# A change to a kernel

A Trainium2 kernel in Tile for eight cores. Each change is traced through the code before it is run; then its result is given, and at the end why.

## The inputs

From the reference program:

~~~python
kernel_name = 'mk_audio_tower_d1_tok_audfeat768_r4_4eade9'
~~~

The reference program's inputs, by name, type and shape, before any split over the cores:

~~~text
x: bfloat16 [128, 125, 192]
L0_tok_gamma: bfloat16 [192]
L0_tok_beta: bfloat16 [192]
L0_tok_w: bfloat16 [192]
L0_tok_b: bfloat16 [1]
L0_attn_w_qkv: bfloat16 [192, 2304]
L0_attn_w_out: bfloat16 [768, 192]
L0_attn_b_out: bfloat16 [192]
L0_ffn_shared_gate: bfloat16 [192, 384]
L0_ffn_shared_up: bfloat16 [192, 384]
L0_ffn_shared_down: bfloat16 [384, 192]
L0_ffn_routed_gate: bfloat16 [3, 192, 384]
L0_ffn_routed_up: bfloat16 [3, 192, 384]
L0_ffn_routed_down: bfloat16 [3, 384, 192]
L0_ffn_router_w: bfloat16 [192, 3]
L0_ffn_routing_bias: bfloat16 [3]
~~~

## The kernel

This version passes the check below.

~~~python
import numpy as np
import ml_dtypes
from contextlib import ExitStack
import concourse.bass as bass
import concourse.tile as tile
from concourse import mybir
BF = mybir.dt.bfloat16
F32 = mybir.dt.float32
I32 = mybir.dt.int32
ACT = mybir.ActivationFunctionType
ALU = mybir.AluOpType
AX = mybir.AxisListType
ET = mybir.EngineType
NB, NT, KP, D = 16, 125, 87, 192
H, DH, E, I = 12, 64, 3, 384
HP = H // 2
INNER = H * DH
GB = 4
NG = NB // GB
GT = GB * KP
CH = 116
NCH = GT // CH
EPS = 1e-5
BIG = 1e26
TAB = "exp_and_others"
TAB0 = "natural_log_exp_and_others"
def input_shard_spec():
    return {"x": (("core_a", "core_b", "hbm"), None, None)}
def kernel(tc, ins, outs):
    nc = tc.nc
    out = outs[0]
    x = ins["x"]
    ident_np = np.eye(128, dtype=np.float32).astype(ml_dtypes.bfloat16)
    iota_np = np.broadcast_to(np.arange(KP, dtype=np.float32), (128, KP)).astype(ml_dtypes.bfloat16)
    cb_np = np.concatenate([ident_np, iota_np], axis=1)
    tri_np = np.where(np.arange(NT)[None, :] < np.arange(128)[:, None], -1e-30, 0.0).astype(np.float32)
    cb_d = nc.inline_tensor(np.ascontiguousarray(cb_np), name="cbf")
    tri_d = nc.inline_tensor(tri_np, name="ctri")
    with ExitStack() as es:
        cp = es.enter_context(tc.sbuf_pool(name="const", bufs=1))
        wk = es.enter_context(tc.sbuf_pool(name="work", bufs=2))
        pp = es.enter_context(tc.psum_pool(name="ps", bufs=8))
        es.enter_context(tc.manual_schedule(engines={ET.PE, ET.Activation, ET.DVE, ET.Pool}))
        TT = nc.vector.tensor_tensor
        STT = nc.vector.scalar_tensor_tensor
        TS = nc.vector.tensor_scalar
        MM = nc.tensor.matmul
        def ps(dtype=F32):
            return pp.tile([128, 512 if dtype == F32 else 1024], dtype, name="bank", tag="bank")
        dma = nc.sync.dma_start
        cb = cp.tile([128, 128 + KP], BF, name="cb")
        tri = cp.tile([128, NT], F32, name="tri")
        x_sb = cp.tile([128, NB, D], BF, name="x_sb")
        gb = cp.tile([128, 3, D], BF, name="gb")
        b0 = cp.tile([128, 1], BF, name="b0")
        xv = x[:, :, :].rearrange("b n d -> n b d")
        def load_x(g):
            dma(out=x_sb[:NT, g * GB:(g + 1) * GB, :], in_=xv[:, g * GB:(g + 1) * GB, :])
        load_x(0)
        dma(out=gb[:, 0, :], in_=ins["L0_tok_gamma"][:].partition_broadcast(128))
        dma(out=gb[:, 1, :], in_=ins["L0_tok_w"][:].partition_broadcast(128))
        dma(out=cb[:, :], in_=cb_d[:, :])
        dma(out=tri[:, :], in_=tri_d[:, :])
        dma(out=gb[:, 2, :], in_=ins["L0_tok_beta"][:].partition_broadcast(128))
        dma(out=b0[:, :], in_=ins["L0_tok_b"][:].partition_broadcast(128))
        wqkv = cp.tile([128, 2, 3 * INNER], BF, name="wqkv")
        dma(out=wqkv[:, 0, :], in_=ins["L0_attn_w_qkv"][0:128, :])
        dma(out=wqkv[64:128, 1, :], in_=ins["L0_attn_w_qkv"][128:192, :])
        load_x(1)
        load_x(2)
        load_x(3)
        ident = cb[:, 0:128]
        iota = cb[:, 128:128 + KP]
        dma(out=x_sb[NT:NT + 1, :, :], in_=ins["L0_attn_b_out"][:].partition_broadcast(NB).unsqueeze(0))
        wo = cp.tile([128, HP, D], BF, name="wo")
        dma(out=wo[:, :, :], in_=ins["L0_attn_w_out"][:, :].rearrange("(a p) d -> p a d", p=128))
        rw = cp.tile([128, 3, E], BF, name="rw")
        rwd = ins["L0_ffn_router_w"]
        dma(out=rw[:, 0, :], in_=rwd[0:128, :])
        dma(out=rw[0:64, 1, :], in_=rwd[128:192, :])
        dma(out=rw[64:128, 1, :], in_=rwd[0:64, :])
        dma(out=rw[:, 2, :], in_=rwd[64:192, :])
        rb = cp.tile([128, E], BF, name="rb")
        dma(out=rb[:, :], in_=ins["L0_ffn_routing_bias"][:].partition_broadcast(128))
        wgu = cp.tile([128, 2, 2, 4, I], BF, name="wgu")
        for j, nm in enumerate(("gate", "up")):
            s = ins["L0_ffn_shared_" + nm]
            r = ins["L0_ffn_routed_" + nm]
            dma(out=wgu[:, 0, j, 0, :], in_=s[0:128, :])
            dma(out=wgu[0:64, 1, j, 0, :], in_=s[128:192, :])
            dma(out=wgu[:, 0, j, 1:4, :], in_=r[:, 0:128, :].rearrange("e k i -> k e i"))
            dma(out=wgu[0:64, 1, j, 1:4, :], in_=r[:, 128:192, :].rearrange("e k i -> k e i"))
        wd = cp.tile([128, 4, 3, D], BF, name="wd")
        dma(out=wd[:, 0, :, :], in_=ins["L0_ffn_shared_down"][:, :].rearrange("(a p) d -> p a d", p=128))
        dma(out=wd[:, 1:4, :, :].rearrange("p e a d -> p (e a) d"),
            in_=ins["L0_ffn_routed_down"][:, :, :].rearrange("e (a p) d -> p (e a) d", p=128))
        ones = cp.tile([128, 1], BF, name="ones")
        P = cp.tile([128, NB, 2 * CH + KP], BF, name="P")
        V1 = [cp.tile([128, GB, H, DH + 1], BF, name=f"V{i}") for i in range(2)]
        zz = cp.tile([128, NB, 2, H], F32, name="zz")
        fl = cp.tile([128, 1], F32, name="fl")
        epst = cp.tile([128, 1], F32, name="epst")
        nc.gpsimd.memset(epst[:, :], EPS)
        mhalf = cp.tile([128, GB], F32, name="mhalf")
        nmr = cp.tile([128, GB], F32, name="nmr")
        nc.gpsimd.memset(mhalf[:, :], -0.5)
        nc.gpsimd.memset(P[96:128, 0:GB, CH:CH + KP], 1.0)
        nc.vector.memset(wqkv[0:64, 1, :], 0.0)
        nc.vector.memset(V1[0][:, :, :, DH:], 1.0)
        nc.vector.memset(P[:, :, 0:CH], 0.0)
        nc.gpsimd.memset(P[96:128, GB:2 * GB, CH:CH + KP], 1.0)
        nc.gpsimd.memset(V1[1][:, :, :, DH:], 1.0)
        nc.gpsimd.memset(ones[:, :], 1.0)
        nc.gpsimd.memset(fl[:, :], 0.0)
        nc.gpsimd.memset(P[:, 0:GB, CH + KP:], 0.0)
        nc.gpsimd.memset(P[96:128, 2 * GB:, CH:CH + KP], 1.0)
        def fills():
            nc.gpsimd.memset(P[:, GB:, CH + KP:], 0.0)
            nc.gpsimd.memset(wgu[64:128, 1, :, :, :].bitcast(F32), 0.0)
            nc.gpsimd.tensor_scalar(out=wd[:].rearrange("p e a d -> p (e a d)"),
                                    in0=wd[:].rearrange("p e a d -> p (e a d)"), scalar1=0.5, scalar2=None, op0=ALU.mult)
        nc.scalar.preload_act_table_set(TAB0)
        gw = cp.tile([128, D], F32, name="gw")
        junk = cp.tile([128, 2, D], F32, name="junk")
        gsum = cp.tile([128, 1], F32, name="gsum")
        bsum = cp.tile([128, 1], F32, name="bsum")
        csum = cp.tile([128, 1], F32, name="csum")
        xn = cp.tile([128, NB, D], BF, name="xn")
        rank = cp.tile([128, NB], F32, name="rank")
        sc = cp.tile([128, NB], F32, name="sc")
        rstd = cp.tile([128, NB], F32, name="rstd")
        mv = cp.tile([128, NB, 2], F32, name="mv")
        G = [dict() for _ in range(NG)]
        def rsqrt(o, var, tmp):
            nc.gpsimd.tensor_scalar(out=tmp, in0=var, scalar1=EPS, scalar2=None, op0=ALU.add)
            nc.gpsimd.tensor_tensor(out=o, in0=tmp, in1=mhalf[:o.shape[0], 0:o.shape[1]], op=ALU.pow)
        ticks = [0]
        due = {}
        def defer(d, f):
            due.setdefault(ticks[0] + d, []).append(f)
        def run(fs):
            for f in fs:
                ticks[0] += 1
                for q in due.pop(ticks[0], []):
                    q()
                f()
        def flush():
            while due:
                ticks[0] += 1
                for q in due.pop(ticks[0], []):
                    q()
        def sel_a(g):
            bs = range(g * GB, (g + 1) * GB)
            gs = slice(g * GB, (g + 1) * GB)
            n = NT
            dot = wk.tile([128, GB], F32, name="dot")
            st = wk.tile([128, GB, 6], F32, name="st")
            t = wk.tile([128, 6, GB], F32, name="tsm")
            s3 = wk.tile([128, 3, GB], BF, name="s3")
            G[g]["s3"] = s3
            mean, var = mv[:n, gs, 0], mv[:n, gs, 1]
            for i, b in enumerate(bs):
                nc.vector.bn_stats(out=st[:n, i, :], in_=x_sb[:n, b, :])
                if i > 0:
                    nc.vector.bn_aggr(out=mv[:n, b - 1, :], in_=st[:n, i - 1, :])
            if g == 0:
                STT(out=gw[:], in0=gb[:, 0, :], scalar=1.0, in1=gb[:, 1, :], op0=ALU.mult, op1=ALU.mult, accum_out=gsum[:])
            nc.vector.bn_aggr(out=mv[:n, bs[-1], :], in_=st[:n, GB - 1, :])
            if g == 0:
                nc.scalar.activation(out=t[:n, 5], in_=var, func=ACT.Ln, bias=epst[:n, 0:1])
                nc.scalar.activation(out=t[:n, 0], in_=t[:n, 5], func=ACT.Exp, scale=-0.5)
                nc.scalar.preload_act_table_set(TAB)
            else:
                TS(out=t[:n, 5], in0=var, scalar1=EPS, scalar2=None, op0=ALU.add)
                ib = wk.tile([128, GB], I32, name="ib")
                TS(out=ib[:n], in0=t[:n, 5].bitcast(I32), scalar1=1, scalar2=None, op0=ALU.arith_shift_right)
                TS(out=t[:n, 0].bitcast(I32), in0=ib[:n], scalar1=-1, scalar2=0x5f375a86, op0=ALU.mult, op1=ALU.add)
                for _ in range(2):
                    TT(out=t[:n, 1], in0=t[:n, 0], in1=t[:n, 0], op=ALU.mult)
                    STT(out=t[:n, 2], in0=t[:n, 1], scalar=-0.5, in1=t[:n, 5], op0=ALU.mult, op1=ALU.mult)
                    STT(out=t[:n, 0], in0=t[:n, 2], scalar=1.5, in1=t[:n, 0], op0=ALU.add, op1=ALU.mult)
            for i, b in enumerate(bs):
                STT(out=junk[:n, i % 2], in0=x_sb[:n, b, :], scalar=1.0, in1=gw[:n], op0=ALU.mult, op1=ALU.mult,
                    accum_out=dot[:n, i:i + 1])
                if g == 0 and i == 0:
                    TS(out=gsum[:], in0=gsum[:], scalar1=-1.0, scalar2=None, op0=ALU.mult)
            def rest():
                TT(out=t[:n, 1], in0=t[:n, 0], in1=t[:n, 0], op=ALU.mult)
                STT(out=t[:n, 2], in0=var, scalar=EPS, in1=t[:n, 1], op0=ALU.add, op1=ALU.mult)
                TS(out=t[:n, 2], in0=t[:n, 2], scalar1=-0.5, scalar2=1.5, op0=ALU.mult, op1=ALU.add)
                TT(out=rstd[:n, gs], in0=t[:n, 0], in1=t[:n, 2], op=ALU.mult)
                STT(out=t[:n, 3], in0=mean, scalar=gsum[:n, 0:1], in1=dot[:n, :], op0=ALU.mult, op1=ALU.add)
                if g == 0:
                    STT(out=nmr[:n], in0=mean, scalar=-1.0, in1=rstd[:n, gs], op0=ALU.mult, op1=ALU.mult)
                    STT(out=junk[:, 0], in0=gb[:, 2, :], scalar=1.0, in1=gb[:, 1, :], op0=ALU.mult, op1=ALU.mult,
                        accum_out=bsum[:])
                    TT(out=csum[:], in0=bsum[:], in1=b0[:], op=ALU.add)
                TT(out=t[:n, 4], in0=t[:n, 3], in1=rstd[:n, gs], op=ALU.mult)
                TS(out=sc[:n, gs], in0=t[:n, 4], scalar1=csum[:n, 0:1], scalar2=None, op0=ALU.add)
                nc.vector.tensor_copy(out=s3[:n, 0], in_=sc[:n, gs])
                TT(out=t[:n, 5], in0=sc[:n, gs], in1=s3[:n, 0], op=ALU.subtract)
                nc.vector.tensor_copy(out=s3[:n, 1], in_=t[:n, 5])
                TT(out=s3[:n, 2], in0=t[:n, 5], in1=s3[:n, 1], op=ALU.subtract)
                for i, b in enumerate(bs):
                    if g == 0:
                        nc.scalar.activation(out=xn[:n, b, :], in_=x_sb[:n, b, :], func=ACT.Identity,
                                             scale=rstd[:n, b:b + 1], bias=nmr[:n, i:i + 1])
                    else:
                        nc.gpsimd.tensor_scalar(out=xn[:n, b, :], in0=x_sb[:n, b, :], scalar1=mv[:n, b, 0:1],
                                                scalar2=rstd[:n, b:b + 1], op0=ALU.subtract, op1=ALU.mult)
            rest()
        def sel_b(g):
            bs = range(g * GB, (g + 1) * GB)
            n = NT
            s3 = G[g]["s3"]
            srow = ps()
            for i, b in enumerate(bs):
                for k in range(3):
                    MM(srow[:n, i * n:(i + 1) * n], lhsT=s3[:n, k, i:i + 1].to_broadcast([n, n]),
                       rhs=ident[:n, :n], start=(k == 0), stop=(k == 2))
            jk = wk.tile([128, NT], BF, name="jk")
            for i, b in enumerate(bs):
                STT(out=jk[:n], in0=srow[:n, i * n:(i + 1) * n], scalar=sc[:n, b:b + 1], in1=tri[:n],
                    op0=ALU.subtract, op1=ALU.is_gt, accum_out=rank[:n, b:b + 1])
                TS(out=P[:n, b, CH:CH + KP], in0=iota[:n], scalar1=rank[:n, b:b + 1], scalar2=None, op0=ALU.is_equal)
        def sel_c(g):
            n = NT
            G[g]["xnT"] = xnT = wk.tile([128, 2, GT], BF, name="xnT")
            for k in range(2):
                gx = ps()
                for i in range(GB):
                    b = g * GB + i
                    MM(gx[:, i * KP:(i + 1) * KP], lhsT=xn[:n, b, k * 64:k * 64 + 128], rhs=P[:n, b, CH:CH + KP],
                       start=True, stop=True)
                if k == 0 or g > 0:
                    nc.scalar.copy(out=xnT[:, k, :], in_=gx[:, 0:GT])
                else:
                    nc.vector.tensor_copy(out=xnT[:, k, :], in_=gx[:, 0:GT])
        def alloc_qkv(g):
            G[g]["qT"] = wk.tile([128, HP, GT], BF, name="qT")
            G[g]["kT"] = wk.tile([128, HP, GT], BF, name="kT")
            G[g]["oT"] = wk.tile([128, HP, GT], BF, name="oT")
        def qk_unit(g, p):
            xnT = G[g]["xnT"]
            for j in range(2):
                t = ps()
                e0 = j * INNER + p * 128
                for k in range(2):
                    MM(t[:, 0:GT], lhsT=wqkv[:, k, e0:e0 + 128], rhs=xnT[:, k, :], start=(k == 0), stop=(k == 1))
                if j == 0:
                    nc.scalar.copy(out=G[g]["qT"][:, p, :], in_=t[:, 0:GT])
                else:
                    (nc.scalar.copy if p % 2 else nc.vector.tensor_copy)(out=G[g]["kT"][:, p, :], in_=t[:, 0:GT])
        def v_unit(g, b):
            xnT = G[g]["xnT"]
            bs = slice(b * KP, (b + 1) * KP)
            for j in range(2):
                t = ps()
                e0 = 2 * INNER + j * 384
                for k in range(2):
                    MM(t[:KP, 0:384], lhsT=xnT[:, k, bs], rhs=wqkv[:, k, e0:e0 + 384], start=(k == 0), stop=(k == 1))
                nc.scalar.copy(out=V1[g % 2][:KP, b, j * 6:(j + 1) * 6, 0:DH],
                               in_=t[:KP, 0:384].rearrange("p (h d) -> p h d", h=6))
        def qkv_units(g):
            alloc_qkv(g)
            return [lambda p=p: qk_unit(g, p) for p in range(HP)] + [lambda b=b: v_unit(g, b) for b in range(GB)]
        def at_r(g, u, mx=False):
            qT, kT = G[g]["qT"], G[g]["kT"]
            b, hf = divmod(u, 2)
            bs = slice(b * KP, (b + 1) * KP)
            w = 3 * KP
            def scores(T, a, bb, start):
                for j in range(3):
                    for par in range(2):
                        r = slice(par * 64, par * 64 + 64)
                        MM(T[par][:KP, j * KP:(j + 1) * KP], lhsT=a[r, hf * 3 + j, bs], rhs=bb[r, hf * 3 + j, bs],
                           start=start, stop=True, skip_group_check=not start)
            if mx:
                S = [ps(), ps()]
                scores(S, qT, kT, True)
                nm = wk.tile([128, 2, 3], BF, name="nm", bufs=1)
                for par in range(2):
                    nc.vector.tensor_reduce(out=nm[:KP, par], in_=S[par][:KP, 0:w].rearrange("p (j m) -> p j m", j=3),
                                            axis=AX.X, op=ALU.max, negate=True)
            T = [ps(), ps()]
            if mx:
                for par in range(2):
                    for j in range(3):
                        MM(T[par][:KP, j * KP:(j + 1) * KP], lhsT=nm[:KP, par, j:j + 1].to_broadcast([KP, KP]),
                           rhs=ident[:KP, :KP], start=(j == 0), stop=False, skip_group_check=True)
            scores(T, kT, qT, not mx)
            at = wk.tile([128, 2, w], BF, name="at", bufs=4)
            for par in range(2):
                nc.scalar.activation(out=at[:KP, par, :], in_=T[par][:KP, 0:w], func=ACT.Exp, scale=DH ** -0.5)
            G[g]["at", u] = at
        def at_c(g, u):
            at = G[g]["at", u]
            b, hf = divmod(u, 2)
            O = ps()
            for j in range(3):
                for par in range(2):
                    i = 2 * j + par
                    MM(O[:KP, i * (DH + 1):(i + 1) * (DH + 1)], lhsT=at[:KP, par, j * KP:(j + 1) * KP],
                       rhs=V1[g % 2][:KP, b, hf * 6 + i, :], start=True, stop=True)
            if hf == 0:
                G[g]["o", b] = wk.tile([128, H, DH], BF, name="o", bufs=3)
            Ov = O[:KP, 0:6 * (DH + 1)].rearrange("p (h d) -> p h d", h=6)
            hs = slice(hf * 6, hf * 6 + 6)
            z = zz[:KP, g * GB + b, :, hs]
            nc.vector.tensor_copy(out=z[:, 0], in_=Ov[:, :, DH])
            nc.vector.reciprocal(out=z[:, 1], in_=z[:, 0])
            TT(out=G[g]["o", b][:KP, hs, :], in0=Ov[:, :, 0:DH], in1=z[:, 1].unsqueeze(2).to_broadcast([KP, 6, DH]), op=ALU.mult)
        def at_x(g, b):
            o = G[g]["o", b]
            tp = ps(BF)
            for p in range(HP):
                nc.tensor.transpose(tp[:, p * 88:p * 88 + KP], in_=o[:KP, 2 * p:2 * p + 2, :].rearrange("p h d -> p (h d)"),
                                    identity=ident[:KP, :KP])
            nc.scalar.copy(out=G[g]["oT"][:, :, b * KP:(b + 1) * KP], in_=tp[:, 0:HP * 88].rearrange("p (a n) -> p a n", a=HP)[:, :, 0:KP])
        def alloc_ffn(g):
            G[g]["h"] = wk.tile([128, NCH, D], F32, name="h")
            G[g]["hn"] = wk.tile([128, NCH, 2 * D], BF, name="hn", bufs=1)
            G[g]["hnT"] = wk.tile([128, 3, GT], BF, name="hnT")
            G[g]["lp"] = None
        def wout(g, c):
            n = CH
            hp = ps()
            hs = hp[:n, 0:D]
            t0 = g * GT + c * CH
            bl = list(range(t0 // KP, (t0 + CH - 1) // KP + 1))
            for i, b in enumerate(bl):
                o = CH + t0 - b * KP
                MM(hs, lhsT=P[:NT + 1, b, o:o + CH], rhs=x_sb[:NT + 1, b, :], start=(i == 0), stop=False)
            for p in range(HP):
                MM(hs, lhsT=G[g]["oT"][:, p, c * CH:(c + 1) * CH], rhs=wo[:, p, :], start=False, stop=(p == HP - 1))
            st = wk.tile([128, 6], F32, name="st2")
            nc.vector.bn_stats(out=st[:n, :], in_=hs)
            nc.scalar.copy(out=G[g]["h"][:n, c, :], in_=hs)
            m2 = wk.tile([128, 4], F32, name="m2", bufs=3)
            nc.vector.bn_aggr(out=m2[:n, 0:2], in_=st[:n, :])
            rsqrt(m2[:n, 2:3], m2[:n, 1:2], m2[:n, 3:4])
            G[g]["m2", c] = m2
        def ln_a(g, c):
            n = CH
            h, m2 = G[g]["h"], G[g]["m2", c]
            hf = wk.tile([128, D], F32, name="hf", bufs=3)
            TS(out=hf[:n, :], in0=h[:n, c, :], scalar1=m2[:n, 0:1], scalar2=m2[:n, 2:3], op0=ALU.subtract, op1=ALU.mult)
            G[g]["hf", c] = hf
        def ln_b(g, c):
            n = CH
            hn, hf = G[g]["hn"], G[g]["hf", c]
            nc.scalar.copy(out=hn[:n, c, 0:D], in_=hf[:n])
            nc.gpsimd.tensor_tensor(out=hn[:n, c, D:], in0=hf[:n], in1=hn[:n, c, 0:D], op=ALU.subtract)
        def tr(g, c):
            n = CH
            hn, hnT = G[g]["hn"], G[g]["hnT"]
            tp = ps(BF)
            for k in range(3):
                nc.tensor.transpose(tp[:, k * CH:(k + 1) * CH], in_=hn[:n, c, k * 128:(k + 1) * 128], identity=ident[:n, :n])
            nc.scalar.copy(out=hnT[:, :, c * CH:(c + 1) * CH], in_=tp[:, 0:3 * CH].rearrange("p (k n) -> p k n", k=3))
        def router(g):
            n = CH
            hnT = G[g]["hnT"]
            lp = ps()
            for c in range(NCH):
                for k in range(3):
                    MM(lp[:n, c * E:(c + 1) * E], lhsT=hnT[:, k, c * CH:(c + 1) * CH], rhs=rw[:, k, :],
                       start=(k == 0), stop=(k == 2))
            r = wk.tile([128, 4, NCH, E], F32, name="r")
            m = wk.tile([128, 2, NCH, 1], F32, name="m")
            TT(out=r[:n, 0], in0=lp[:n, 0:NCH * E].rearrange("p (c e) -> p c e", c=NCH),
               in1=rb[:n].unsqueeze(1).to_broadcast([n, NCH, E]), op=ALU.add)
            nc.scalar.activation(out=r[:n, 1], in_=r[:n, 0], func=ACT.Exp, scale=-1.0)
            G[g]["cw"] = cw = wk.tile([128, NCH, E], F32, name="cw")
            def rest():
                TS(out=r[:n, 1], in0=r[:n, 1], scalar1=1.0, scalar2=None, op0=ALU.add)
                nc.vector.reciprocal(out=r[:n, 0], in_=r[:n, 1])
                nc.vector.tensor_reduce(out=m[:n, 0], in_=r[:n, 0], axis=AX.X, op=ALU.min)
                TT(out=r[:n, 1], in0=r[:n, 0], in1=m[:n, 0].to_broadcast([n, NCH, E]), op=ALU.not_equal)
                TT(out=m[:n, 1], in0=r[:n, 1, :, 1:2], in1=r[:n, 1, :, 2:3], op=ALU.mult)
                kp = r[:n, 2]
                TS(out=kp[:, :, 0:1], in0=m[:n, 1], scalar1=-1.0, scalar2=1.0, op0=ALU.mult, op1=ALU.add)
                STT(out=kp[:, :, 1:2], in0=m[:n, 1], scalar=1.0, in1=r[:n, 1, :, 2:3], op0=ALU.add, op1=ALU.subtract)
                nc.vector.tensor_copy(out=kp[:, :, 2:3], in_=r[:n, 1, :, 2:3])
                TT(out=r[:n, 1], in0=kp, in1=r[:n, 0], op=ALU.mult)
                nc.vector.tensor_reduce(out=m[:n, 0], in_=r[:n, 1], axis=AX.X, op=ALU.add)
                nc.vector.reciprocal(out=m[:n, 1], in_=m[:n, 0])
                TT(out=cw[:n], in0=r[:n, 1], in1=m[:n, 1].to_broadcast([n, NCH, E]), op=ALU.mult)
            defer(1, rest)
        def gu_units(g):
            G[g]["hT"] = hT = wk.tile([128, 4, 3, GT], BF, name="hT")
            hnT = G[g]["hnT"]
            def unit(e, it):
                q = []
                for j in range(2):
                    q.append(ps())
                    for k in range(2):
                        MM(q[j][:, 0:GT], lhsT=wgu[:, k, j, e, it * 128:(it + 1) * 128], rhs=hnT[:, k, :],
                           start=(k == 0), stop=(k == 1))
                th = wk.tile([128, GT], F32, name="th", bufs=3)
                sg = wk.tile([128, GT], BF, name="sg", bufs=3)
                nc.scalar.activation(out=th[:], in_=q[0][:, 0:GT], func=ACT.Tanh, scale=0.5)
                pool = (e * 3 + it) % 3 > 0
                if pool:
                    us = wk.tile([128, GT], BF, name="us", bufs=3)
                    nc.scalar.copy(out=us[:], in_=q[1][:, 0:GT])
                def rest():
                    STT(out=sg[:], in0=th[:], scalar=1.0, in1=q[0][:, 0:GT], op0=ALU.add, op1=ALU.mult)
                    if pool:
                        TT(out=hT[:, e, it, :], in0=us[:], in1=sg[:], op=ALU.mult)
                    else:
                        TT(out=hT[:, e, it, :], in0=q[1][:, 0:GT], in1=sg[:], op=ALU.mult)
                defer(1, rest)
            return [lambda e=e, it=it: unit(e, it) for e in range(4) for it in range(3)]
        def dn_units(g, last=False):
            hT, h, cw = G[g]["hT"], G[g]["h"], G[g]["cw"]
            n = CH
            y = wk.tile([128, NCH, D + 2], BF, name="y")
            def unit(c):
                dn = [ps(), ps()]
                for e in range(4):
                    for it in range(3):
                        MM(dn[e // 2][:n, (e % 2) * D:(e % 2 + 1) * D], lhsT=hT[:, e, it, c * CH:(c + 1) * CH],
                           rhs=wd[:, e, it, :], start=(it == 0), stop=(it == 2))
                a = wk.tile([128, D], F32, name="a")
                TT(out=a[:n], in0=dn[0][:n, 0:D], in1=h[:n, c, :], op=ALU.add)
                for e in range(1, 4):
                    STT(out=(y[:n, c, 0:D] if e == 3 else a[:n]), in0=dn[e // 2][:n, (e % 2) * D:(e % 2 + 1) * D],
                        scalar=cw[:n, c, e - 1:e], in1=a[:n], op0=ALU.mult, op1=ALU.add)
            us = [lambda c=c: unit(c) for c in range(NCH)]
            if last:
                return send3(g, y, us)
            return us + [lambda: send(g, y)]
        def flag(y):
            am = wk.tile([128, 1], F32, name="am", bufs=1)
            nc.vector.tensor_reduce(out=am[:KP], in_=zz[:KP].rearrange("p b a h -> p (b a h)"), axis=AX.X, op=ALU.max)
            TS(out=fl[:KP], in0=am[:KP], scalar1=BIG, scalar2=0.0, op0=ALU.is_lt, op1=ALU.is_equal)
            nc.vector.tensor_copy(out=y[:CH, 0, D:], in_=fl[:CH].to_broadcast([CH, 2]))
        ov = out[:, :, :].rearrange("b k d -> (b k) d").rearrange("(r g c p) d -> g c p r d", r=8, g=NG, c=NCH)
        def send(g, y):
            ev = [wk.tile([128, 8, D + 2], BF, name=f"ev{c}") for c in range(NCH)]
            es2 = ExitStack()
            cc = es2.enter_context(tc.collective(replica_groups=[list(range(8))],
                                                 shared_outs=[e[:CH, :, 0:D] for e in ev], sems=1))
            (recv,) = cc.sems
            inc = 0
            for c in range(NCH):
                inc += cc.remote_dma_broadcast_einops(ev[c][:CH, :, 0:D], y[:CH, c, 0:D], remote_sem=recv,
                                                      repeat="R p f -> S p R f")
            def rest():
                cc.wait_inc(recv, inc, acquire=[e[:CH, :, 0:D] for e in ev])
                es2.close()
                for c in range(NCH):
                    dma(out=ov[g, c], in_=ev[c][:CH, :, 0:D])
            defer(5, rest)
        def send3(g, y, us):
            ev = G[g]["ev"] = [wk.tile([128, 8, D + 2], BF, name=f"ev{c}") for c in range(NCH)]
            es2 = ExitStack()
            w = [D + 2, D, D]
            cc = []
            def first():
                flag(y)
                cc.append(es2.enter_context(tc.collective(replica_groups=[list(range(8))],
                                                          shared_outs=[ev[c][:CH, :, 0:w[c]] for c in range(NCH)], sems=NCH)))
            def one(c):
                us[c]()
                cc[0].remote_dma_broadcast_einops(ev[c][:CH, :, 0:w[c]], y[:CH, c, 0:w[c]], remote_sem=cc[0].sems[c],
                                                  repeat="R p f -> S p R f")
            def last():
                for c in range(NCH):
                    cc[0].wait_inc(cc[0].sems[c], 16, acquire=[ev[c][:CH, :, 0:w[c]]])
                    dma(out=ov[g, c], in_=ev[c][:CH, :, 0:D])
                es2.close()
            return [first] + [lambda c=c: one(c) for c in range(NCH)] + [last]
        def tail_steps(g, mx=False):
            alloc_ffn(g)
            R = lambda u: at_r(g, u, mx)
            C = lambda u: at_c(g, u)
            X = lambda b: at_x(g, b)
            W = lambda c: wout(g, c)
            A = lambda c: ln_a(g, c)
            B = lambda c: ln_b(g, c)
            Tr = lambda c: tr(g, c)
            seq = [
                (R, 0, R, 1), (C, 0, R, 2), (C, 1, R, 3), (C, 2, R, 4), (X, 0, C, 3, R, 5), (C, 4, R, 6),
                (X, 1, C, 5, R, 7), (W, 0, C, 6), (X, 2, C, 7), (A, 0, W, 1), (B, 0, X, 3), (A, 1),
                (B, 1, Tr, 0, W, 2), (), (Tr, 1, A, 2), (B, 2), (), (Tr, 2), (lambda _: router(g), 0)]
            def step(st):
                for i in range(0, len(st), 2):
                    st[i](st[i + 1])
            return [lambda st=st: step(st) for st in seq]
        def merge(a, b):
            na, nb = len(a), len(b)
            j = 0
            r = []
            for i, f in enumerate(a):
                r.append(f)
                while j < nb and (j + 1) * na <= (i + 1) * nb:
                    r.append(b[j])
                    j += 1
            return r + b[j:]
        sel_a(0)
        sel_b(0)
        sel_c(0)
        q0 = qkv_units(0)
        run([lambda: sel_a(1)] + q0[:7] + [lambda: (sel_b(1), fills())] + q0[7:] + [lambda: sel_c(1)])
        for g in range(NG):
            pre = [lambda: sel_a(g + 2)] if g + 2 < NG else []
            mid = [lambda: sel_b(g + 2)] if g + 2 < NG else []
            post = [lambda: sel_c(g + 2)] if g + 2 < NG else []
            gu = gu_units(g - 1) if g > 0 else []
            dn = dn_units(g - 1) if g > 0 else []
            qk = qkv_units(g + 1) if g + 1 < NG else [lambda: None] * 4
            fill = gu[:3] + pre + gu[3:] + qk[:3] + dn + mid + qk[3:] + post
            run(merge(tail_steps(g), fill))
        run(gu_units(NG - 1) + [lambda: None])
        run(dn_units(NG - 1, True))
        flush()
        bp = ps()
        MM(bp[:1, 0:8], lhsT=ones[:CH, 0:1], rhs=G[NG - 1]["ev"][0][:CH, :, D:D + 1].rearrange("p r o -> p (r o)"),
           start=True, stop=True)
        bad = cp.tile([1, 1], mybir.dt.int32, name="bad")
        nbf = cp.tile([1, 1], F32, name="nbf")
        nc.vector.tensor_reduce(out=nbf[:], in_=bp[:1, 0:8], axis=AX.X, op=ALU.add)
        nc.vector.tensor_copy(out=bad[:], in_=nbf[:])
        nbad = nc.values_load(bad[:1, :1], min_val=0, max_val=8 * 128)
        with tc.If(nbad > 0):
            for g in range(NG):
                sel_c(g)
                for stage in (qkv_units, lambda g: tail_steps(g, True), gu_units, dn_units):
                    run(stage(g))
                    flush()
~~~

## The check

Each version is built for the chip and then run in the instruction-level simulator with its race detector on. The run must end, and the outputs must be finite and agree with the reference within bounds. A version can fail by a data race, a semaphore race, a deadlock, NaN or inf, wrong values, a read of memory that it has not written, or a refusal by the build. The simulator fills memory that was never written with NaN and refuses most reads of bytes that still belong to an earlier tile. Tile gives a tile its slot at its first write; tiles of one tag take their slots in the order in which the code first writes them, while other ready work may be reordered; a deadlock over slots is found when the kernel is built. The race detector takes semaphore waits and drains, with what follows from them, as order. Queue order serves between TensorE's matmuls and transposes, except in the row-tile case below; on another engine it does not order a compute instruction's write after an earlier compute instruction's read, whatever the distance. It also counts as data races, when nothing orders them, two engines on one PSUM bank and 32-partition quadrant, reads included; two matmuls from different row tiles of one tiling mode into one bank and quadrant; and two Pool instructions in which different Q7 cores both read or both write the same 16 partitions, the cores being counted from each operand's start partition. A wait on an engine's compute instruction covers its earlier compute instructions. Most reads of SBUF or PSUM bytes last written under another tensor's name are refused, padding included.

## Change 1, to the kernel above

~~~diff
--- before.py
+++ after.py
@@ -63,10 +63,10 @@
         dma(out=tri[:, :], in_=tri_d[:, :])
         dma(out=gb[:, 2, :], in_=ins["L0_tok_beta"][:].partition_broadcast(128))
         dma(out=b0[:, :], in_=ins["L0_tok_b"][:].partition_broadcast(128))
+        load_x(1)
         wqkv = cp.tile([128, 2, 3 * INNER], BF, name="wqkv")
         dma(out=wqkv[:, 0, :], in_=ins["L0_attn_w_qkv"][0:128, :])
         dma(out=wqkv[64:128, 1, :], in_=ins["L0_attn_w_qkv"][128:192, :])
-        load_x(1)
         load_x(2)
         load_x(3)
         ident = cb[:, 0:128]
@@ -97,12 +97,13 @@
         ones = cp.tile([128, 1], BF, name="ones")
         P = cp.tile([128, NB, 2 * CH + KP], BF, name="P")
         V1 = [cp.tile([128, GB, H, DH + 1], BF, name=f"V{i}") for i in range(2)]
-        zz = cp.tile([128, NB, 2, H], F32, name="zz")
+        zz = cp.tile([128, NB, H], F32, name="zz")
+        am = cp.tile([128, 4], F32, name="am")
         fl = cp.tile([128, 1], F32, name="fl")
         epst = cp.tile([128, 1], F32, name="epst")
         nc.gpsimd.memset(epst[:, :], EPS)
         mhalf = cp.tile([128, GB], F32, name="mhalf")
-        nmr = cp.tile([128, GB], F32, name="nmr")
+        nmr = cp.tile([128, NB], F32, name="nmr")
         nc.gpsimd.memset(mhalf[:, :], -0.5)
         nc.gpsimd.memset(P[96:128, 0:GB, CH:CH + KP], 1.0)
         nc.vector.memset(wqkv[0:64, 1, :], 0.0)
@@ -117,8 +118,6 @@
         def fills():
             nc.gpsimd.memset(P[:, GB:, CH + KP:], 0.0)
             nc.gpsimd.memset(wgu[64:128, 1, :, :, :].bitcast(F32), 0.0)
-            nc.gpsimd.tensor_scalar(out=wd[:].rearrange("p e a d -> p (e a d)"),
-                                    in0=wd[:].rearrange("p e a d -> p (e a d)"), scalar1=0.5, scalar2=None, op0=ALU.mult)
         nc.scalar.preload_act_table_set(TAB0)
         gw = cp.tile([128, D], F32, name="gw")
         junk = cp.tile([128, 2, D], F32, name="junk")
@@ -144,71 +143,113 @@
                 for q in due.pop(ticks[0], []):
                     q()
                 f()
+        def chain(fs, first=1, per=1):
+            for i, f in enumerate(fs):
+                defer(first + i // per, f)
         def flush():
             while due:
                 ticks[0] += 1
                 for q in due.pop(ticks[0], []):
                     q()
-        def sel_a(g):
+        def sel_a(g, per=1):
             bs = range(g * GB, (g + 1) * GB)
             gs = slice(g * GB, (g + 1) * GB)
             n = NT
             dot = wk.tile([128, GB], F32, name="dot")
             st = wk.tile([128, GB, 6], F32, name="st")
             t = wk.tile([128, 6, GB], F32, name="tsm")
+            ib = wk.tile([128, GB], I32, name="ib")
             s3 = wk.tile([128, 3, GB], BF, name="s3")
             G[g]["s3"] = s3
             mean, var = mv[:n, gs, 0], mv[:n, gs, 1]
-            for i, b in enumerate(bs):
-                nc.vector.bn_stats(out=st[:n, i, :], in_=x_sb[:n, b, :])
-                if i > 0:
-                    nc.vector.bn_aggr(out=mv[:n, b - 1, :], in_=st[:n, i - 1, :])
-            if g == 0:
-                STT(out=gw[:], in0=gb[:, 0, :], scalar=1.0, in1=gb[:, 1, :], op0=ALU.mult, op1=ALU.mult, accum_out=gsum[:])
-            nc.vector.bn_aggr(out=mv[:n, bs[-1], :], in_=st[:n, GB - 1, :])
-            if g == 0:
-                nc.scalar.activation(out=t[:n, 5], in_=var, func=ACT.Ln, bias=epst[:n, 0:1])
-                nc.scalar.activation(out=t[:n, 0], in_=t[:n, 5], func=ACT.Exp, scale=-0.5)
-                nc.scalar.preload_act_table_set(TAB)
-            else:
-                TS(out=t[:n, 5], in0=var, scalar1=EPS, scalar2=None, op0=ALU.add)
-                ib = wk.tile([128, GB], I32, name="ib")
-                TS(out=ib[:n], in0=t[:n, 5].bitcast(I32), scalar1=1, scalar2=None, op0=ALU.arith_shift_right)
-                TS(out=t[:n, 0].bitcast(I32), in0=ib[:n], scalar1=-1, scalar2=0x5f375a86, op0=ALU.mult, op1=ALU.add)
-                for _ in range(2):
-                    TT(out=t[:n, 1], in0=t[:n, 0], in1=t[:n, 0], op=ALU.mult)
-                    STT(out=t[:n, 2], in0=t[:n, 1], scalar=-0.5, in1=t[:n, 5], op0=ALU.mult, op1=ALU.mult)
-                    STT(out=t[:n, 0], in0=t[:n, 2], scalar=1.5, in1=t[:n, 0], op0=ALU.add, op1=ALU.mult)
-            for i, b in enumerate(bs):
-                STT(out=junk[:n, i % 2], in0=x_sb[:n, b, :], scalar=1.0, in1=gw[:n], op0=ALU.mult, op1=ALU.mult,
+            y, y2, a, u, r, v = (t[:n, i] for i in range(6))
+            def bn(i):
+                nc.vector.bn_stats(out=st[:n, i, :], in_=x_sb[:n, bs[i], :])
+            def ag(i):
+                nc.vector.bn_aggr(out=mv[:n, bs[i], :], in_=st[:n, i, :])
+            def dt(i):
+                STT(out=junk[:n, i % 2], in0=x_sb[:n, bs[i], :], scalar=1.0, in1=gw[:n], op0=ALU.mult, op1=ALU.mult,
                     accum_out=dot[:n, i:i + 1])
-                if g == 0 and i == 0:
-                    TS(out=gsum[:], in0=gsum[:], scalar1=-1.0, scalar2=None, op0=ALU.mult)
-            def rest():
-                TT(out=t[:n, 1], in0=t[:n, 0], in1=t[:n, 0], op=ALU.mult)
-                STT(out=t[:n, 2], in0=var, scalar=EPS, in1=t[:n, 1], op0=ALU.add, op1=ALU.mult)
-                TS(out=t[:n, 2], in0=t[:n, 2], scalar1=-0.5, scalar2=1.5, op0=ALU.mult, op1=ALU.add)
-                TT(out=rstd[:n, gs], in0=t[:n, 0], in1=t[:n, 2], op=ALU.mult)
-                STT(out=t[:n, 3], in0=mean, scalar=gsum[:n, 0:1], in1=dot[:n, :], op0=ALU.mult, op1=ALU.add)
-                if g == 0:
-                    STT(out=nmr[:n], in0=mean, scalar=-1.0, in1=rstd[:n, gs], op0=ALU.mult, op1=ALU.mult)
-                    STT(out=junk[:, 0], in0=gb[:, 2, :], scalar=1.0, in1=gb[:, 1, :], op0=ALU.mult, op1=ALU.mult,
-                        accum_out=bsum[:])
-                    TT(out=csum[:], in0=bsum[:], in1=b0[:], op=ALU.add)
-                TT(out=t[:n, 4], in0=t[:n, 3], in1=rstd[:n, gs], op=ALU.mult)
-                TS(out=sc[:n, gs], in0=t[:n, 4], scalar1=csum[:n, 0:1], scalar2=None, op0=ALU.add)
-                nc.vector.tensor_copy(out=s3[:n, 0], in_=sc[:n, gs])
-                TT(out=t[:n, 5], in0=sc[:n, gs], in1=s3[:n, 0], op=ALU.subtract)
-                nc.vector.tensor_copy(out=s3[:n, 1], in_=t[:n, 5])
-                TT(out=s3[:n, 2], in0=t[:n, 5], in1=s3[:n, 1], op=ALU.subtract)
-                for i, b in enumerate(bs):
+            def acts():
+                nc.scalar.activation(out=v, in_=var, func=ACT.Ln, bias=epst[:n, 0:1])
+                nc.scalar.activation(out=y, in_=v, func=ACT.Exp, scale=-0.5)
+            def sq():
+                TT(out=y2, in0=y, in1=y, op=ALU.mult)
+            def vy():
+                STT(out=a, in0=var, scalar=EPS, in1=y2, op0=ALU.add, op1=ALU.mult)
+            def wf():
+                TS(out=a, in0=a, scalar1=-0.5, scalar2=1.5, op0=ALU.mult, op1=ALU.add)
+            def yw():
+                TT(out=y, in0=y, in1=a, op=ALU.mult)
+            def shift():
+                TS(out=ib[:n], in0=v.bitcast(I32), scalar1=1, scalar2=None, op0=ALU.arith_shift_right)
+            def magic():
+                TS(out=y.bitcast(I32), in0=ib[:n], scalar1=-1, scalar2=0x5f375a86, op0=ALU.mult, op1=ALU.add)
+            def ve():
+                TS(out=v, in0=var, scalar1=EPS, scalar2=None, op0=ALU.add)
+            def cen():
+                STT(out=u, in0=mean, scalar=gsum[:n, 0:1], in1=dot[:n, :], op0=ALU.mult, op1=ALU.add)
+            def uy():
+                TT(out=u, in0=u, in1=y, op=ALU.mult)
+            def fin():
+                TT(out=r, in0=u, in1=a, op=ALU.mult)
+            def rs():
+                TT(out=rstd[:n, gs], in0=y, in1=a, op=ALU.mult)
+            def nm():
+                STT(out=nmr[:n, gs], in0=mean, scalar=-1.0, in1=rstd[:n, gs], op0=ALU.mult, op1=ALU.mult)
+            def sc1():
+                TS(out=s3[:n, 0], in0=r, scalar1=csum[:n, 0:1], scalar2=None, op0=ALU.add)
+                TS(out=sc[:n, gs], in0=r, scalar1=csum[:n, 0:1], scalar2=None, op0=ALU.add)
+            def sc2():
+                TT(out=s3[:n, 1], in0=sc[:n, gs], in1=s3[:n, 0], op=ALU.subtract)
+                TT(out=v, in0=sc[:n, gs], in1=s3[:n, 0], op=ALU.subtract)
+            def sc3():
+                TT(out=s3[:n, 2], in0=v, in1=s3[:n, 1], op=ALU.subtract)
+            def norm():
+                for b in bs:
                     if g == 0:
                         nc.scalar.activation(out=xn[:n, b, :], in_=x_sb[:n, b, :], func=ACT.Identity,
-                                             scale=rstd[:n, b:b + 1], bias=nmr[:n, i:i + 1])
+                                             scale=rstd[:n, b:b + 1], bias=nmr[:n, b:b + 1])
                     else:
-                        nc.gpsimd.tensor_scalar(out=xn[:n, b, :], in0=x_sb[:n, b, :], scalar1=mv[:n, b, 0:1],
-                                                scalar2=rstd[:n, b:b + 1], op0=ALU.subtract, op1=ALU.mult)
-            rest()
+                        nc.gpsimd.tensor_scalar(out=xn[:n, b, :], in0=x_sb[:n, b, :], scalar1=rstd[:n, b:b + 1],
+                                                scalar2=nmr[:n, b:b + 1], op0=ALU.mult, op1=ALU.add)
+            if g == 0:
+                for i in range(GB):
+                    bn(i)
+                    if i > 0:
+                        ag(i - 1)
+                STT(out=gw[:], in0=gb[:, 0, :], scalar=1.0, in1=gb[:, 1, :], op0=ALU.mult, op1=ALU.mult, accum_out=gsum[:])
+                ag(GB - 1)
+                acts()
+                STT(out=junk[:, 0], in0=gb[:, 2, :], scalar=1.0, in1=gb[:, 1, :], op0=ALU.mult, op1=ALU.mult,
+                    accum_out=bsum[:])
+                TS(out=gsum[:], in0=gsum[:], scalar1=-1.0, scalar2=None, op0=ALU.mult)
+                dt(0)
+                TT(out=csum[:], in0=bsum[:], in1=b0[:], op=ALU.add)
+                dt(1)
+                sq()
+                dt(2)
+                vy()
+                dt(3)
+                wf()
+                cen()
+                rs()
+                uy()
+                nm()
+                fin()
+                norm()
+                sc1()
+                sc2()
+                sc3()
+                return
+            fs = [lambda: bn(0), lambda: bn(1), lambda: (ag(0), bn(2)), lambda: (ag(1), bn(3)), lambda: (ag(2), dt(0)),
+                  lambda: (ag(3), dt(1))]
+            if g == 1:
+                fs += [lambda: (acts(), nc.scalar.preload_act_table_set(TAB), dt(2)), lambda: dt(3)]
+            else:
+                fs += [lambda: (ve(), dt(2)), shift, lambda: (dt(3), magic()), sq, vy, wf, yw, cen, sq, vy, wf, yw]
+            fs += [lambda: (sq(), cen()), vy, lambda: (wf(), uy()), lambda: (rs(), fin()), nm, lambda: (sc1(), norm()), sc2, sc3]
+            chain(fs, per=per)
         def sel_b(g):
             bs = range(g * GB, (g + 1) * GB)
             n = NT
@@ -218,11 +259,17 @@
                 for k in range(3):
                     MM(srow[:n, i * n:(i + 1) * n], lhsT=s3[:n, k, i:i + 1].to_broadcast([n, n]),
                        rhs=ident[:n, :n], start=(k == 0), stop=(k == 2))
-            jk = wk.tile([128, NT], BF, name="jk")
+            jk = wk.tile([128, 2, NT], BF, name="jk")
+            def rk(b, i):
+                STT(out=jk[:n, i % 2], in0=srow[:n, i * n:(i + 1) * n], scalar=sc[:n, b:b + 1], in1=tri[:n],
+                    op0=ALU.subtract, op1=ALU.is_gt, accum_out=rank[:n, b:b + 1])
+            def oh(b):
+                TS(out=P[:n, b, CH:CH + KP], in0=iota[:n], scalar1=rank[:n, b:b + 1], scalar2=None, op0=ALU.is_equal)
             for i, b in enumerate(bs):
-                STT(out=jk[:n], in0=srow[:n, i * n:(i + 1) * n], scalar=sc[:n, b:b + 1], in1=tri[:n],
-                    op0=ALU.subtract, op1=ALU.is_gt, accum_out=rank[:n, b:b + 1])
-                TS(out=P[:n, b, CH:CH + KP], in0=iota[:n], scalar1=rank[:n, b:b + 1], scalar2=None, op0=ALU.is_equal)
+                rk(b, i)
+                if i > 0:
+                    oh(b - 1)
+            oh(bs[-1])
         def sel_c(g):
             n = NT
             G[g]["xnT"] = xnT = wk.tile([128, 2, GT], BF, name="xnT")
@@ -306,10 +353,10 @@
                 G[g]["o", b] = wk.tile([128, H, DH], BF, name="o", bufs=3)
             Ov = O[:KP, 0:6 * (DH + 1)].rearrange("p (h d) -> p h d", h=6)
             hs = slice(hf * 6, hf * 6 + 6)
-            z = zz[:KP, g * GB + b, :, hs]
-            nc.vector.tensor_copy(out=z[:, 0], in_=Ov[:, :, DH])
-            nc.vector.reciprocal(out=z[:, 1], in_=z[:, 0])
-            TT(out=G[g]["o", b][:KP, hs, :], in0=Ov[:, :, 0:DH], in1=z[:, 1].unsqueeze(2).to_broadcast([KP, 6, DH]), op=ALU.mult)
+            z = zz[:KP, g * GB + b, hs]
+            nc.vector.reciprocal(out=z, in_=Ov[:, :, DH])
+            ob = G[g]["o", b]
+            defer(1, lambda: TT(out=ob[:KP, hs, :], in0=Ov[:, :, 0:DH], in1=z.unsqueeze(2).to_broadcast([KP, 6, DH]), op=ALU.mult))
         def at_x(g, b):
             o = G[g]["o", b]
             tp = ps(BF)
@@ -337,9 +384,11 @@
             nc.vector.bn_stats(out=st[:n, :], in_=hs)
             nc.scalar.copy(out=G[g]["h"][:n, c, :], in_=hs)
             m2 = wk.tile([128, 4], F32, name="m2", bufs=3)
-            nc.vector.bn_aggr(out=m2[:n, 0:2], in_=st[:n, :])
-            rsqrt(m2[:n, 2:3], m2[:n, 1:2], m2[:n, 3:4])
+            def stat():
+                nc.vector.bn_aggr(out=m2[:n, 0:2], in_=st[:n, :])
+                rsqrt(m2[:n, 2:3], m2[:n, 1:2], m2[:n, 3:4])
             G[g]["m2", c] = m2
+            chain([stat, lambda: None, lambda: None, lambda: ln_a(g, c), lambda: ln_b(g, c)])
         def ln_a(g, c):
             n = CH
             h, m2 = G[g]["h"], G[g]["m2", c]
@@ -372,21 +421,21 @@
                in1=rb[:n].unsqueeze(1).to_broadcast([n, NCH, E]), op=ALU.add)
             nc.scalar.activation(out=r[:n, 1], in_=r[:n, 0], func=ACT.Exp, scale=-1.0)
             G[g]["cw"] = cw = wk.tile([128, NCH, E], F32, name="cw")
-            def rest():
-                TS(out=r[:n, 1], in0=r[:n, 1], scalar1=1.0, scalar2=None, op0=ALU.add)
-                nc.vector.reciprocal(out=r[:n, 0], in_=r[:n, 1])
-                nc.vector.tensor_reduce(out=m[:n, 0], in_=r[:n, 0], axis=AX.X, op=ALU.min)
-                TT(out=r[:n, 1], in0=r[:n, 0], in1=m[:n, 0].to_broadcast([n, NCH, E]), op=ALU.not_equal)
-                TT(out=m[:n, 1], in0=r[:n, 1, :, 1:2], in1=r[:n, 1, :, 2:3], op=ALU.mult)
-                kp = r[:n, 2]
-                TS(out=kp[:, :, 0:1], in0=m[:n, 1], scalar1=-1.0, scalar2=1.0, op0=ALU.mult, op1=ALU.add)
-                STT(out=kp[:, :, 1:2], in0=m[:n, 1], scalar=1.0, in1=r[:n, 1, :, 2:3], op0=ALU.add, op1=ALU.subtract)
-                nc.vector.tensor_copy(out=kp[:, :, 2:3], in_=r[:n, 1, :, 2:3])
-                TT(out=r[:n, 1], in0=kp, in1=r[:n, 0], op=ALU.mult)
-                nc.vector.tensor_reduce(out=m[:n, 0], in_=r[:n, 1], axis=AX.X, op=ALU.add)
-                nc.vector.reciprocal(out=m[:n, 1], in_=m[:n, 0])
-                TT(out=cw[:n], in0=r[:n, 1], in1=m[:n, 1].to_broadcast([n, NCH, E]), op=ALU.mult)
-            defer(1, rest)
+            kp = r[:n, 2]
+            chain([
+                lambda: TS(out=r[:n, 1], in0=r[:n, 1], scalar1=1.0, scalar2=None, op0=ALU.add),
+                lambda: nc.vector.reciprocal(out=r[:n, 0], in_=r[:n, 1]),
+                lambda: nc.vector.tensor_reduce(out=m[:n, 0], in_=r[:n, 0], axis=AX.X, op=ALU.min),
+                lambda: TT(out=r[:n, 1], in0=r[:n, 0], in1=m[:n, 0].to_broadcast([n, NCH, E]), op=ALU.not_equal),
+                lambda: TT(out=m[:n, 1], in0=r[:n, 1, :, 1:2], in1=r[:n, 1, :, 2:3], op=ALU.mult),
+                lambda: (TS(out=kp[:, :, 0:1], in0=m[:n, 1], scalar1=-1.0, scalar2=1.0, op0=ALU.mult, op1=ALU.add),
+                         STT(out=kp[:, :, 1:2], in0=m[:n, 1], scalar=1.0, in1=r[:n, 1, :, 2:3], op0=ALU.add, op1=ALU.subtract),
+                         nc.vector.tensor_copy(out=kp[:, :, 2:3], in_=r[:n, 1, :, 2:3])),
+                lambda: TT(out=r[:n, 1], in0=kp, in1=r[:n, 0], op=ALU.mult),
+                lambda: nc.vector.tensor_reduce(out=m[:n, 0], in_=r[:n, 1], axis=AX.X, op=ALU.add),
+                lambda: nc.vector.reciprocal(out=m[:n, 1], in_=m[:n, 0]),
+                lambda: TS(out=r[:n, 3], in0=r[:n, 1], scalar1=0.5, scalar2=None, op0=ALU.mult),
+                lambda: TT(out=cw[:n], in0=r[:n, 3], in1=m[:n, 1].to_broadcast([n, NCH, E]), op=ALU.mult)])
         def gu_units(g):
             G[g]["hT"] = hT = wk.tile([128, 4, 3, GT], BF, name="hT")
             hnT = G[g]["hnT"]
@@ -404,13 +453,13 @@
                 if pool:
                     us = wk.tile([128, GT], BF, name="us", bufs=3)
                     nc.scalar.copy(out=us[:], in_=q[1][:, 0:GT])
-                def rest():
-                    STT(out=sg[:], in0=th[:], scalar=1.0, in1=q[0][:, 0:GT], op0=ALU.add, op1=ALU.mult)
+                def fin():
                     if pool:
                         TT(out=hT[:, e, it, :], in0=us[:], in1=sg[:], op=ALU.mult)
                     else:
                         TT(out=hT[:, e, it, :], in0=q[1][:, 0:GT], in1=sg[:], op=ALU.mult)
-                defer(1, rest)
+                defer(1, lambda: STT(out=sg[:], in0=th[:], scalar=1.0, in1=q[0][:, 0:GT], op0=ALU.add, op1=ALU.mult))
+                defer(2, fin)
             return [lambda e=e, it=it: unit(e, it) for e in range(4) for it in range(3)]
         def dn_units(g, last=False):
             hT, h, cw = G[g]["hT"], G[g]["h"], G[g]["cw"]
@@ -423,18 +472,29 @@
                         MM(dn[e // 2][:n, (e % 2) * D:(e % 2 + 1) * D], lhsT=hT[:, e, it, c * CH:(c + 1) * CH],
                            rhs=wd[:, e, it, :], start=(it == 0), stop=(it == 2))
                 a = wk.tile([128, D], F32, name="a")
-                TT(out=a[:n], in0=dn[0][:n, 0:D], in1=h[:n, c, :], op=ALU.add)
-                for e in range(1, 4):
+                def acc(e):
                     STT(out=(y[:n, c, 0:D] if e == 3 else a[:n]), in0=dn[e // 2][:n, (e % 2) * D:(e % 2 + 1) * D],
-                        scalar=cw[:n, c, e - 1:e], in1=a[:n], op0=ALU.mult, op1=ALU.add)
+                        scalar=(cw[:n, c, e - 1:e] if e else 0.5), in1=(a[:n] if e else h[:n, c, :]),
+                        op0=ALU.mult, op1=ALU.add)
+                acc(0)
+                if last:
+                    for e in range(1, 4):
+                        acc(e)
+                else:
+                    for e in range(1, 4):
+                        defer(e, lambda e=e: acc(e))
             us = [lambda c=c: unit(c) for c in range(NCH)]
             if last:
                 return send3(g, y, us)
             return us + [lambda: send(g, y)]
         def flag(y):
-            am = wk.tile([128, 1], F32, name="am", bufs=1)
-            nc.vector.tensor_reduce(out=am[:KP], in_=zz[:KP].rearrange("p b a h -> p (b a h)"), axis=AX.X, op=ALU.max)
-            TS(out=fl[:KP], in0=am[:KP], scalar1=BIG, scalar2=0.0, op0=ALU.is_lt, op1=ALU.is_equal)
+            zf = zz[:KP].rearrange("p b h -> p (b h)")
+            nc.vector.tensor_reduce(out=am[:KP, 0:1], in_=zf, axis=AX.X, op=ALU.max)
+            nc.vector.tensor_reduce(out=am[:KP, 1:2], in_=zf, axis=AX.X, op=ALU.min)
+            TS(out=am[:KP, 2:3], in0=am[:KP, 0:1], scalar1=BIG, scalar2=None, op0=ALU.is_lt)
+            TS(out=am[:KP, 3:4], in0=am[:KP, 1:2], scalar1=1.0 / BIG, scalar2=None, op0=ALU.is_gt)
+            TT(out=am[:KP, 2:3], in0=am[:KP, 2:3], in1=am[:KP, 3:4], op=ALU.mult)
+            TS(out=fl[:KP], in0=am[:KP, 2:3], scalar1=-1.0, scalar2=1.0, op0=ALU.mult, op1=ALU.add)
             nc.vector.tensor_copy(out=y[:CH, 0, D:], in_=fl[:CH].to_broadcast([CH, 2]))
         ov = out[:, :, :].rearrange("b k d -> (b k) d").rearrange("(r g c p) d -> g c p r d", r=8, g=NG, c=NCH)
         def send(g, y):
@@ -478,13 +538,11 @@
             C = lambda u: at_c(g, u)
             X = lambda b: at_x(g, b)
             W = lambda c: wout(g, c)
-            A = lambda c: ln_a(g, c)
-            B = lambda c: ln_b(g, c)
             Tr = lambda c: tr(g, c)
             seq = [
                 (R, 0, R, 1), (C, 0, R, 2), (C, 1, R, 3), (C, 2, R, 4), (X, 0, C, 3, R, 5), (C, 4, R, 6),
-                (X, 1, C, 5, R, 7), (W, 0, C, 6), (X, 2, C, 7), (A, 0, W, 1), (B, 0, X, 3), (A, 1),
-                (B, 1, Tr, 0, W, 2), (), (Tr, 1, A, 2), (B, 2), (), (Tr, 2), (lambda _: router(g), 0)]
+                (X, 1, C, 5, R, 7), (W, 0, C, 6), (X, 2, C, 7), (W, 1), (X, 3), (Tr, 0), (W, 2), (Tr, 1), (), (), (),
+                (Tr, 2), (lambda _: router(g), 0)]
             def step(st):
                 for i in range(0, len(st), 2):
                     st[i](st[i + 1])
@@ -503,7 +561,7 @@
         sel_b(0)
         sel_c(0)
         q0 = qkv_units(0)
-        run([lambda: sel_a(1)] + q0[:7] + [lambda: (sel_b(1), fills())] + q0[7:] + [lambda: sel_c(1)])
+        run([lambda: sel_a(1, 2)] + q0[:7] + [lambda: None, lambda: sel_b(1)] + q0[7:] + [lambda: sel_c(1), fills])
         for g in range(NG):
             pre = [lambda: sel_a(g + 2)] if g + 2 < NG else []
             mid = [lambda: sel_b(g + 2)] if g + 2 < NG else []
@@ -511,9 +569,9 @@
             gu = gu_units(g - 1) if g > 0 else []
             dn = dn_units(g - 1) if g > 0 else []
             qk = qkv_units(g + 1) if g + 1 < NG else [lambda: None] * 4
-            fill = gu[:3] + pre + gu[3:] + qk[:3] + dn + mid + qk[3:] + post
+            fill = pre + gu + qk[:3] + dn + qk[3:8] + mid + qk[8:] + post
             run(merge(tail_steps(g), fill))
-        run(gu_units(NG - 1) + [lambda: None])
+        run(gu_units(NG - 1) + [lambda: None] * 2)
         run(dn_units(NG - 1, True))
         flush()
         bp = ps()
~~~

### Trace

1. Hunks in the diff's order.
 - `load_x(1)` moves ahead of the `wqkv` loads; same queue, same bytes.
 - `zz` loses a dimension, `am` becomes a const tile, `nmr` grows to `[128, NB]`.
 - `fills` loses the 0.5 scaling of `wd`; `chain` is added.
 - `sel_a` becomes a list of small steps, spread over ticks for g>0; tiles `tsm`, `ib`, `s3`, `dot`, `st`.
 - `sel_b`: `jk` gets two halves, rank and one-hot are staggered.
 - `at_c`: reciprocal straight from PSUM, and the multiply is deferred one tick, holding bank `O`.
 - `wout`: statistics, `ln_a` and `ln_b` are chained at +1, +4, +5.
 - `router`: a chain of 11 steps, 0.5 folded into `cw`.
 - `gu_units`: the multiply comes at +2. `dn_units`: `acc(1..3)` come at +1..+3 unless `last`.
 - `flag`: min and max over `zz`.
 - `tail_steps`: A and B steps removed. The driver: new positions in `fill`, `per=2` for g=1, two idle ticks before the last `dn`.

2. Halving. `acc(0)` uses `0.5` on the shared expert, and `cw` comes from `r[:n, 3] = 0.5 * r[:n, 1]`. Before, `wd` itself carried 0.5 for all four experts. Plane 3 of `r` exists (`[128, 4, NCH, E]`). The value is unchanged.

3. `at_c`. Does `at_x` meet `o` before the deferred multiply? C1 stands in step index 2, so its multiply is emitted at the next tick at the latest, before X0 in index 4. C3 at index 4 precedes X1 at 6, C5 at 6 precedes X2 at 8, C7 at 8 precedes X3 at 10. Due work runs before `f()`. This closes. The reciprocal reads one PSUM input and writes SBUF on the Vector engine, which is legal.

4. PSUM banks in the merged loop. A `gu` unit keeps two banks until +2, a `dn` unit one until +1 and one until +3, and C one until +1. Two adjacent `gu` units hold 4; a step (X0, C3, R5) after one takes 2+1+1+2 = 6. Eight banks cover these.

5. `sel_a(1, 2)`. Its list has 6+2+8 = 16 entries, two per tick. `sel_a` runs at tick 1, so entries are due at ticks 2 to 9. Seven units take ticks 2 to 8, the idle lambda takes 9, and `sel_b(1)` runs at 10. All of `s3` is emitted first. Closed.

6. `sel_a(2)`, in the loop at g=0. The list is 6 base entries; 12 in the else branch (`ve/dt2`, `shift`, `dt3/magic`, `sq`, `vy`, `wf`, `yw`, `cen`, `sq`, `vy`, `wf`, `yw`); 8 at the end. That is 26 entries at one per tick. `sc1`, the first write of `s3`, is index 6+12+5 = 23, due 24 ticks after the call; `sc3` is due 26 after.

7. Where does `sel_b(2)` fall? At g=0 `gu` and `dn` are empty, so `fill = pre + gu + qk[:3] + dn + qk[3:8] + mid + qk[8:] + post` has 1+3+5+1+2+1 = 13 entries; `pre` is j=0, `mid` is j=9, `post` is j=12. `seq` has 6+11+2 = 19 steps. `merge` appends b[j] once `(j + 1) * na <= (i + 1) * nb`.
 - j=0: 19 <= 13(i+1) gives i+1 = 2, so `sel_a(2)` is at tick 2+1 = 3.
 - j=9: 190 <= 13(i+1) gives i+1 = 15, so `sel_b(2)` is at tick 15+10 = 25.
 - j=12: 247 <= 13(i+1) gives i+1 = 19, so `sel_c(2)` is at tick 32.

 `sc1` is due at 3+24 = 27, `sc2` at 28, `sc3` at 29. `sel_b(2)` at tick 25 is emitted before all three.

8. What does that read? `lhsT=s3[:n, k, i:i + 1].to_broadcast([n, n])` reads the `s3` tile allocated in `sel_a(2)`, for which no write has been traced. `rk` reads `sc[:n, b:b + 1]` for b = 8..11, columns of a const tile that nothing has written. Could tracked dependencies repair this? They order an access after earlier traced writers; the later `sc1` would be ordered after the read as a write-after-read. The read therefore has no producer. `s3` would hold no slot, or the bytes of an earlier `s3`; the `sc` columns are unwritten memory. This is certain on every schedule.

9. The same trial for `sel_a(3)` at g=1: `fill` has 29 entries, `pre` at tick 2 and `mid` at j=24, i+1 = ceil(475/29) = 17, tick 42. `sc3` is due at 28. That group closes, so the fault belongs to the short fill of g=0.

10. `wout` to `tr` in the merged g=0 run. W0 is index 7, Tr0 index 11; fills after a[7]..a[10] number 7-4 = 3, so 7 ticks pass and `ln_b` at +5 is in time. In the recovery branch `run(stage(g))` has no fill: W0 is tick 8, `ln_b` due 13, Tr0 tick 12. There `hn` chunk 0 is transposed before its write is traced. W1 at 10 gives `ln_b` at 15, with Tr1 at 14: the same fault again.

11. The `a` tag in recovery has two slots. Three `dn` units on consecutive ticks t, t+1, t+2 write a third `a` at t+2, while `acc(3)` of the first is emitted at t+3 on the same Vector queue. Under the manual order that is a slot cycle at build. In the merged g=1 run the units fall at t, t+1, t+3 (j=16, 17, 18 give i+1 = 12, 12, 13), where due work frees the slot first.

12. Forecast. Three faults stand. The earliest in program order, on the main path and certain, is `sel_b(2)` reading `s3` and `sc` two to four ticks before their first writes. The recovery branch adds a second read of this kind and a slot cycle on `a`, which the build could report first as a deadlock. The read without a writer is ranked first.

Verdict before the run: it reads memory that it has not written, or goes out of bounds (chance of passing: 3 in 100).

### Result

The version deadlocked.

~~~text
concourse.bass_interp.DeadlockException: Deadlock detected!
Tile a_3669 (needed by I-3670, InstTensorScalarPtr from kernel.py::476) is waiting for a slot of tag 'a' (without tag= or offset=, a tile's tag is its name) of pool 'work' (bufs=2); all of that tag's slots are held by a_3634, a_3651.
If the tiles on a line above must be live at the same time, raise bufs= for their tag or give some of them another tag.
Core 0, ins I-3671, InstTensorScalarPtr from kernel.py::476 deadlocked waiting for instruction I-3670, InstTensorScalarPtr from kernel.py::476 to start in instruction I-3671
Core 0, ins I-3672, InstTensorScalarPtr from kernel.py::476 deadlocked waiting for instruction I-3671, InstTensorScalarPtr from kernel.py::476 to start in instruction I-3672
Core 0, ins I-3679, InstRemoteDMABroadcastHostgenTriggerAnt from kernel.py::508 deadlocked waiting for instruction I-3671, InstTensorScalarPtr from kernel.py::476 to complete in instruction I-3679
Core 0, ins I-3680, InstRemoteDMABroadcastHostgenTriggerAnt from kernel.py::508 deadlocked waiting for instruction I-3679, InstRemoteDMABroadcastHostgenTriggerAnt from kernel.py::508 to start in instruction I-3680
Core 0, ins I-3681, InstRemoteDMABroadcastHostgenTriggerAnt from kernel.py::508 deadlocked waiting for instruction I-3680, InstRemoteDMABroadcastHostgenTriggerAnt from kernel.py::508 to start in instruction I-3681
Core 0, ins I-3682, InstTensorScalarPtr from kernel.py::476 deadlocked waiting for instruction I-3680, InstRemoteDMABroadcastHostgenTriggerAnt from /
~~~

## Trying a fix

Step 11: `a_3634` and `a_3651` hold both slots, `a_3669` needs a third at I-3670, while I-3671 would free one. Three `a` slots supply it. Steps 7 and 10 give two read faults; `send` likewise precedes the last `acc(3)`. All three are mended here.

~~~diff
--- before.py
+++ after.py
@@ -472,5 +472,5 @@
                         MM(dn[e // 2][:n, (e % 2) * D:(e % 2 + 1) * D], lhsT=hT[:, e, it, c * CH:(c + 1) * CH],
                            rhs=wd[:, e, it, :], start=(it == 0), stop=(it == 2))
-                a = wk.tile([128, D], F32, name="a")
+                a = wk.tile([128, D], F32, name="a", bufs=3)
                 def acc(e):
                     STT(out=(y[:n, c, 0:D] if e == 3 else a[:n]), in0=dn[e // 2][:n, (e % 2) * D:(e % 2 + 1) * D],
@@ -487,5 +487,5 @@
             if last:
                 return send3(g, y, us)
-            return us + [lambda: send(g, y)]
+            return us + [lambda: defer(2, lambda: send(g, y))]
         def flag(y):
             zf = zz[:KP].rearrange("p b h -> p (b h)")
@@ -542,5 +542,5 @@
             seq = [
                 (R, 0, R, 1), (C, 0, R, 2), (C, 1, R, 3), (C, 2, R, 4), (X, 0, C, 3, R, 5), (C, 4, R, 6),
-                (X, 1, C, 5, R, 7), (W, 0, C, 6), (X, 2, C, 7), (W, 1), (X, 3), (Tr, 0), (W, 2), (Tr, 1), (), (), (),
+                (X, 1, C, 5, R, 7), (W, 0, C, 6), (X, 2, C, 7), (W, 1), (X, 3), (W, 2), (Tr, 0), (), (Tr, 1), (), (),
                 (Tr, 2), (lambda _: router(g), 0)]
             def step(st):
@@ -564,5 +564,5 @@
         run([lambda: sel_a(1, 2)] + q0[:7] + [lambda: None, lambda: sel_b(1)] + q0[7:] + [lambda: sel_c(1), fills])
         for g in range(NG):
-            pre = [lambda: sel_a(g + 2)] if g + 2 < NG else []
+            pre = [lambda: sel_a(g + 2, 1 if g else 2)] if g + 2 < NG else []
             mid = [lambda: sel_b(g + 2)] if g + 2 < NG else []
             post = [lambda: sel_c(g + 2)] if g + 2 < NG else []
~~~

Three units now have three `a` slots, for 768 more bytes per partition. `send` falls due no earlier than the last `acc(3)` and behind it in the list. With `per=2`, `sel_a(2)` ends at tick 16, before `sel_b(2)` at 25. Unfilled gaps from W to Tr become 5, 5 and 6 ticks, with 19 steps kept. The main risk is a further ordering or slot fault that the build's deadlock hid; the tick counts show none. Chance of passing: 83 in 100.

The patched version passed the check.

The pass confirms that the build finds slots for every `a` and that the outputs agree with the reference; the patched version was not run on a chip. No run shows that the `tc.If` branch was taken, and no run tested the four edits apart. The patch cures the fault for the check. It gives up 768 bytes per partition, sends two ticks later, and packs `sel_a(2)` into 13 ticks instead of 26.

## Why change 1 failed

A tile takes its slot at its first write, in the order of the code, as the check states. What would free a slot is the last read of the first `a`, in its `acc(3)`, and that stands later in the same manual order, so waiting cannot help. Before the change all four accumulations sat inside `unit`: each `a` was finished before the next unit's first write, and two slots sufficed. On the merged main path the fill's spacing protects the tag.

On a chip. The build stops while the instructions are being ordered, so no program exists and nothing reaches a chip.

The trace in hindsight. Step 11 reached the cause, but step 12 ranked it below the read in step 8. It noted that "the build could report first as a deadlock", yet forecast a read of unwritten memory. The check states that a slot deadlock is found when the kernel is built; a read such as step 8's, of memory that was not yet written, is caught by the simulator, which needs a built program.

Step 8's fault recounts correctly: `sel_b(2)` at tick 25, `sc1` at 27, `sc3` at 29 (not run alone). In the patched version two entries per tick put `sc3` at 16. Step 10's early `tr` in the branch also recounts (12 before 13, 14 before 15; not run alone). The reordered `seq` puts Tr0 at tick 13 and Tr1 at 15, where due work runs first, and keeps 19 steps.

Step 9 miscounts: `mid` is j=25 at g=1, so i+1 = ceil(494/29) = 18 and `sel_b(3)` is at tick 44, not 42; its conclusion stands. Step 4 overcounts a `gu` unit: `q[0]` is last read at +1, and `q[1]` is held until +2 only where `pool` is false; that errs on the safe side.

No step visited `lambda: send(g, y)`, so "Three faults stand" in step 12 leaves one out. In the branch it falls at t+3, while `acc(3)` of units 1 and 2 is due at t+4 and t+5. On the main path at g=1 it falls at tick 34 and unit 2's `acc(3)` at 35. The patched version defers `send` by two ticks, to 36 there. In the branch both are due at t+5, and `acc(3)` stands first in that tick's list.

To carry over. When steps of a unit are deferred by ticks, count live tiles per tag and place every consumer on the tick line, on each path that runs the units, unmerged fallback included. Rank a slot cycle, found at build, ahead of faults that need a run.
